# A change to a kernel

A Trainium2 kernel in raw Bass. Each change is traced through the code before it is run; then its result is given, and at the end why.

## The inputs

From the reference program:

~~~python
kernel_name = 'mk_conv_preact_d2_conv_nchw256_0f5889'
~~~

The reference program's inputs, by name, type and shape:

~~~text
x: float32 [2, 256, 96, 96]
L0_conv_w_off: float32 [27, 256, 3, 3]
L0_conv_b_off: float32 [27]
L0_conv_w_dcn: float32 [256, 256, 3, 3]
L0_conv_b_dcn: float32 [256]
L0_conv_gamma: float32 [256]
L0_conv_beta: float32 [256]
L1_conv_w_off: float32 [27, 256, 3, 3]
L1_conv_b_off: float32 [27]
L1_conv_w_dcn: float32 [256, 256, 3, 3]
L1_conv_b_dcn: float32 [256]
L1_conv_gamma: float32 [256]
L1_conv_beta: float32 [256]
L1_conv_bn_mean: float32 [256]
L1_conv_bn_var: float32 [256]
~~~

## The kernel

This version passes the check below. Parts that the changes do not touch are left out, as marked.

~~~python
import concourse.bass as bass
from concourse import mybir
from contextlib import ExitStack
F32 = mybir.dt.float32
F16 = mybir.dt.float16
I32 = mybir.dt.int32
U32 = mybir.dt.uint32
ALU = mybir.AluOpType
ACT = mybir.ActivationFunctionType
AX = mybir.AxisListType.X
P = 128
TAPS = 9
OFFS = 27
OPAD = 32
RB = 4
TILE = 128
MACRO = 4
MPX = TILE * MACRO
CORNERS = 4
PAIR = 2
SLOTS = 3
GN_EPS = 1e-5
BN_EPS = 1e-5
WRANGE = 64.0
GROUP = 8
class Shapes:
    def __init__(self, x):
        self.B, self.C, self.H, self.W = x.shape
        self.KC = self.C // P
        self.HW = self.H * self.W
        self.NB = self.H // RB
        self.BPX = RB * self.W
        self.BT = self.BPX // TILE
        self.NT = self.B * self.HW // TILE
        self.NM = self.NT // MACRO
        self.TH, self.TW = self.H + 1, self.W + 1
        self.CH = 1536 if self.HW % 3072 == 0 else 512
        self.NCH = self.HW // self.CH
        assert self.NB % 2 == 0 and self.NM % 2 == 0 and self.NCH % 2 == 0
        assert self.H == self.W and self.HW % MPX == 0 and self.BPX % TILE == 0 and self.W + 2 <= P
class Link:
    def __init__(self, eng, sem):
        self.eng, self.sem, self.at = eng, sem, 0
    def __call__(self, instruction):
        self.at += 1
        instruction.then_inc(self.sem, 1)
        self.eng.wait_ge(self.sem, self.at)
class Tools:
    def __init__(self, nc, sh, keep):
        self.nc, self.sh, self.keep = nc, sh, keep
    def sem(self, name):
        return self.keep.enter_context(self.nc.semaphore(name))
    def sb(self, name, shape, dt, stack=None):
        return (stack or self.keep).enter_context(self.nc.sbuf_tensor(name, shape, dt))
    def ps(self, name, shape, dt, stack):
        return stack.enter_context(self.nc.psum_tensor(name, shape, dt))
def open_count(t, K, eng, sem):
    i, K.opened = K.opened, K.opened + 1
    eng.dma_start(K.opening[0:1, i * P:(i + 1) * P], K.dram["ident"][0:1, :]).then_inc(sem, 16)
def newton_rsqrt(dve, link, v, root, out, tmp):
    link(dve.reciprocal(out, root))
    link(dve.tensor_tensor(tmp, out, out, ALU.mult))
    link(dve.tensor_tensor(tmp, tmp, v, ALU.mult))
    link(dve.tensor_scalar(tmp, tmp, -0.5, 1.5, ALU.mult, ALU.add))
    link(dve.tensor_tensor(out, out, tmp, ALU.mult))
def phase_constants(t, K, dram):
    nc, sh = t.nc, t.sh
    loaded, zero_ready, zeroed = t.sem("const_loaded"), t.sem("zero_ready"), t.sem("border_zeroed")
    rows = sh.TH
    with ExitStack() as st:
        zeros = t.sb("zeros", [P, 2 * sh.C], F32, st)
        block = st.enter_context(nc.Block())
        @block.vector
        def _(dve):
            dve.memset(zeros[:, :], 0.0).then_inc(zero_ready, 1)
        @block.sync
        def _(sp):
            n = 0
            for dst, src in ((K.ident, dram["ident"]), (K.gmat, dram["gmat"]), (K.fold, dram["fold"])):
                sp.dma_start(dst[:, :], src).then_inc(loaded, 16)
                n += 16
            sp.wait_ge(zero_ready, 1)
            z = 0
            for b in range(sh.B):
                tab = dram["table"][b * sh.TH * sh.TW:(b + 1) * sh.TH * sh.TW, :].rearrange(
                    "(y x) (s c) -> y x s c", x=sh.TW, c=sh.C)
                for slot, (dy, dx) in enumerate(((0, 0), (1, 0), (0, 1), (1, 1))):
                    sp.dma_start(tab[dy * sh.H, :, slot, :], zeros[0:sh.TW, 0:sh.C]).then_inc(zeroed, 16)
                    sp.dma_start(tab[1 - dy:1 - dy + sh.H, dx * sh.W, slot, :],
                                 zeros[0:sh.H, 0:sh.C]).then_inc(zeroed, 16)
                    z += 32
            sp.wait_ge(loaded, n)
            sp.wait_ge(zeroed, z)
    assert rows <= P
def phase_input_stats(t, K, x):
    nc, sh = t.nc, t.sh
    loaded = [t.sem(f"in_loaded{i}") for i in range(2)]
    used = t.sem("in_used")
    src = x.rearrange("b (k p) h w -> (b k) p (h w)", p=P)
    with ExitStack() as st:
        xin = [t.sb(f"stat_in{i}", [P, sh.CH], F32, st) for i in range(2)]
        block = st.enter_context(nc.Block())
        @block.sync
        def _(sp):
            with sp.Fori(0, sh.B * sh.KC) as bk:
                for c in range(sh.NCH):
                    sp.wait_ge(used, bk * sh.NCH + (c + 1))
                    sp.dma_start(xin[c % 2][:, :], src[bk, :, c * sh.CH:(c + 1) * sh.CH])\
                        .then_inc(loaded[c % 2], 16)
        @block.vector
        def _(dve):
            dve.sem_inc(used, 2)
            with dve.Fori(0, sh.B * sh.KC) as bk:
                for c in range(sh.NCH):
                    dve.wait_ge(loaded[c % 2], bk * (8 * sh.NCH) + 16 * (c // 2 + 1))
                    for j in range(sh.CH // 512):
                        i = dve.bn_stats(K.xstats[:, bk, c * (sh.CH // 512) + j, :],
                                         xin[c % 2][:, j * 512:(j + 1) * 512])
                    i.then_inc(used, 1)
def phase_group_norm(t, K, tag):
    nc, sh = t.nc, t.sh
# ... lines 122 to 126 left out
    with ExitStack() as st:
# ... lines 128 to 138 left out
        def _(dve):
            link = Link(dve, dve_step)
            for i in range(n):
                link(dve.bn_aggr(mv[:, i, :], K.xstats[:, i, :, :].rearrange("p a b -> p (a b)")))
            dve.tensor_copy(mean[:, :], mv[:, :, 0]).then_inc(mean_ready, 1)
            dve.wait_ge(mean_summed, 1)
            link(dve.tensor_copy(gmean[:, :], ps_mean[:, 0:n]))
            link(dve.tensor_tensor(dev[:, :], mean[:, :], gmean[:, :], ALU.subtract))
            link(dve.tensor_tensor(dev[:, :], dev[:, :], dev[:, :], ALU.mult))
            dve.tensor_tensor(dev[:, :], dev[:, :], mv[:, :, 1], ALU.add).then_inc(var_ready, 1)
            dve.wait_ge(var_summed, 1)
            dve.tensor_scalar(var[:, :], ps_var[:, 0:n], GN_EPS, None, ALU.add).then_inc(root_asked, 1)
            dve.wait_ge(root_done, 1)
            newton_rsqrt(dve, link, var[:, :], root[:, :], K.gscale[:, :], tmp[:, :])
            link(dve.tensor_tensor(tmp[:, :], gmean[:, :], K.gscale[:, :], ALU.mult))
            dve.tensor_scalar(K.gshift[:, :], tmp[:, :], -1.0, None, ALU.mult)
        @block.tensor
        def _(pe):
            pe.wait_ge(mean_ready, 1)
            pe.matmul(ps_mean[:, 0:n], K.gmat[:, :], mean[:, :], start=True, stop=True).then_inc(mean_summed, 1)
            pe.wait_ge(var_ready, 1)
            pe.matmul(ps_var[:, 0:n], K.gmat[:, :], dev[:, :], start=True, stop=True).then_inc(var_summed, 1)
        @block.scalar
        def _(act):
            act.wait_ge(root_asked, 1)
            act.activation(root[:, :], var[:, :], ACT.Sqrt).then_inc(root_done, 1)
def phase_weights(t, K, w, tag):
    nc, sh = t.nc, t.sh
# ... lines 167 to 170 left out
    with ExitStack() as st:
# ... lines 172 to 179 left out
        def _(sp):
            sp.dma_start(wd[:, :].rearrange("p (k n) -> p k n", k=sh.KC),
                         w["w_dcn"].rearrange("(k p) t o -> p k (t o)", p=P)).then_inc(wd_loaded, 16)
            sp.dma_start(wo[:, :].rearrange("p (k n) -> p k n", k=sh.KC),
                         w["w_off"].rearrange("(k p) t o -> p k (t o)", p=P)).then_inc(wo_loaded, 16)
            for j in range(sh.BT):
                sp.dma_start(K.boff[:, j, :], w["b_off"].rearrange("(a n) -> a n", a=1)
                             .to_broadcast([P, OFFS])).then_inc(small_loaded, 16)
            for i, name in enumerate(K.vec_names):
                sp.dma_start(K.vecs[:, i, :], w[name]).then_inc(small_loaded, 16)
            sp.wait_ge(small_loaded, 16 * (sh.BT + len(K.vec_names)))
        @block.vector
        def _(dve):
            link = Link(dve, dve_step)
            link(dve.memset(K.woh[:, :, :], 0.0))
            link(dve.memset(K.wol[:, :, :], 0.0))
            dve.wait_ge(wo_loaded, 16)
            dve.tensor_reduce(amax[:, 1:2], wo[:, :], AX, ALU.max, apply_absolute_value=True).then_inc(max_ready, 1)
            dve.wait_ge(wd_loaded, 16)
            dve.tensor_reduce(amax[:, 0:1], wd[:, :], AX, ALU.max, apply_absolute_value=True).then_inc(max_ready, 1)
            dve.wait_ge(max_done, 1)
            link(dve.tensor_scalar(K.unscale[:, :], gmax[:, :], 1e-30, 1.0 / WRANGE, ALU.max, ALU.mult))
            link(dve.reciprocal(inv[:, :], K.unscale[:, :]))
            link(dve.tensor_scalar(K.woh[:, :, 0:OFFS], wo3, inv[:, 1:2], None, ALU.mult))
            dve.scalar_tensor_tensor(K.wol[:, :, 0:OFFS], wo3, inv[:, 1:2], K.woh[:, :, 0:OFFS],
                                     ALU.mult, ALU.subtract)
            link(dve.tensor_scalar(K.wdh[:, :], wd[:, :], inv[:, 0:1], None, ALU.mult))
            dve.scalar_tensor_tensor(K.wdl[:, :], wd[:, :], inv[:, 0:1], K.wdh[:, :], ALU.mult, ALU.subtract)
        @block.gpsimd
        def _(pool):
            pool.wait_ge(max_ready, 2)
            pool.partition_all_reduce(gmax[:, :], amax[:, :], P, bass.bass_isa.ReduceOp.max).then_inc(max_done, 1)
def phase_prepare(t, K, x, table, tag):
    nc, sh = t.nc, t.sh
    NB, W, KC = sh.NB, sh.W, sh.KC
    HR = RB + 2
    PT = 2 * sh.BT
    CHAIN = 12
    raw_loaded = [t.sem(f"raw_loaded{i}{tag}") for i in range(2)]
    normed = t.sem(f"normed{tag}")
    high_done = t.sem(f"high_done{tag}")
    low_done = t.sem(f"low_done{tag}")
    halo_done = t.sem(f"halo_done{tag}")
    turned = t.sem(f"turned{tag}")
    staged = t.sem(f"staged{tag}")
    written = [t.sem(f"tab_written{i}{tag}") for i in range(2)]
    conv_done = t.sem(f"off_conv{tag}")
    om_copied = t.sem(f"om_copied{tag}")
    om_turned = t.sem(f"om_turned{tag}")
    om_done = t.sem(f"om_done{tag}")
    mask_exp = t.sem(f"mask_exp{tag}")
    coords = t.sem(f"coords{tag}")
    base_loaded = t.sem(f"base_loaded{tag}")
    pads = t.sem(f"pads{tag}")
    xsrc = x.rearrange("b (k p) h w -> b p k (h w)", p=P)
    tab = table.rearrange("(b y x) (s c) -> b y x s c", y=sh.TH, x=sh.TW, c=sh.C)
    with ExitStack() as st:
        raw = [t.sb(f"raw{i}{tag}", [P, KC, HR, W], F32, st) for i in range(2)]
        xn = [t.sb(f"xn{i}{tag}", [P, KC, HR, W], F32, st) for i in range(2)]
        xh = [t.sb(f"xh{i}{tag}", [P, KC, HR, W + 2], F16, st) for i in range(2)]
        xl = [t.sb(f"xl{i}{tag}", [P, KC, HR, W + 2], F16, st) for i in range(2)]
        stage = [t.sb(f"stage{i}{tag}", [W, RB, sh.C], F32, st) for i in range(2)]
        om_sb = [t.sb(f"om_sb{i}{tag}", [P, sh.BPX], F32, st) for i in range(2)]
        base = t.sb(f"base{tag}", [P, sh.NT, 2 * TAPS], F32, st)
        row_base = t.sb(f"row_base{tag}", [P, sh.NT, TAPS], F32, st)
        om = t.sb(f"om{tag}", [P, PT, OFFS], F32, st)
        mask = t.sb(f"mask{tag}", [P, PT, TAPS], F32, st)
        pos = t.sb(f"pos{tag}", [P, PT, 2 * TAPS], F32, st)
        whole = t.sb(f"whole{tag}", [P, PT, 2 * TAPS], I32, st)
        up = t.sb(f"up{tag}", [P, PT, 2 * TAPS], F32, st)
        low = t.sb(f"low{tag}", [P, PT, 2 * TAPS], F32, st)
# ... lines 251 to 253 left out
        below_m = t.sb(f"below_m{tag}", [P, PT, TAPS], F32, st)
        row = t.sb(f"row{tag}", [P, PT, TAPS], F32, st)
        ps_x = [t.ps(f"ps_x{i}{tag}", [P, RB * sh.C], F32, st) for i in range(2)]
        ps_om = [t.ps(f"ps_om{i}{tag}", [P, 512], F32, st) for i in range(2)]
        ps_ot = [t.ps(f"ps_ot{i}{tag}", [P, 512], F32, st) for i in range(2)]
        block = st.enter_context(nc.Block())
        def blocks(eng, body):
            with eng.Fori(0, sh.B) as b:
                body(b * NB, b, 0, 0, 1, HR, "top", None)
                body(b * NB + 1, b, 1, 1, 2, HR, "second", None)
                body(b * NB + 2, b, 2, 0, 2, HR, "third", None)
                with eng.Fori(0, NB // 2 - 2) as q:
                    body(b * NB + q * 2 + 3, b, q * 2 + 3, 1, 2, HR, "odd", b * (NB // 2) + q)
                    body(b * NB + q * 2 + 4, b, q * 2 + 4, 0, 2, HR, "even", b * (NB // 2) + q)
                body(b * NB + (NB - 1), b, NB - 1, 1, 2, HR - 1, "bottom", b * (NB // 2) + (NB // 2 - 2))
        @block.gpsimd
        def _(pool):
            def load(n, b, r, par, lo, hi, place, pair):
                pool.wait_ge(normed, n + 1)
                pool.dma_start(raw[par][:, :, lo:hi, :].rearrange("p k r w -> p k (r w)"),
                               xsrc[b, :, :, bass.ds(r * (RB * W) + (lo - 1) * W, (hi - lo) * W)])\
                    .then_inc(raw_loaded[par], 16)
            blocks(pool, load)
        @block.scalar
        def _(act):
            act.sem_inc(normed, 2)
            act.sem_inc(om_copied, 2)
            def copy_offsets(n, par):
                act.wait_ge(conv_done, n + 3)
                act.wait_ge(om_turned, n + 1)
                act.activation(om_sb[par][:, :], ps_om[par][:, 0:sh.BPX], ACT.Copy).then_inc(om_copied, 1)
            def exp_mask(n, pair):
                act.wait_ge(om_done, n + 3)
                act.wait_ge(coords, (pair + 1) * CHAIN)
                act.activation(mask[:, :, :], om[:, :, 2 * TAPS:3 * TAPS], ACT.Exp, scale=-1.0)\
                    .then_inc(mask_exp, 1)
            def norm(n, b, r, par, lo, hi, place, pair):
                act.wait_ge(raw_loaded[par], n * 8 + (16 - 8 * par))
                act.wait_ge(turned, n + 2)
                act.wait_ge(low_done, n + 1)
                act.nop(nofuse=True)
                for k in range(KC):
                    i = act.activation(xn[par][:, k, lo:hi, :], raw[par][:, k, lo:hi, :], ACT.Identity,
                                       bias=K.gshift[:, bass.ds(b * KC + k, 1)],
                                       scale=K.gscale[:, bass.ds(b * KC + k, 1)])
                i.then_inc(normed, 1)
                act.wait_ge(normed, n + 3)
                act.wait_ge(conv_done, n + 1)
                act.wait_ge(halo_done, n + 2)
                for k in range(KC):
                    i = act.activation(xh[par][:, k, lo:hi, 1:W + 1], xn[par][:, k, lo:hi, :], ACT.Copy)
                i.then_inc(high_done, 1)
                if place == "even":
                    exp_mask(n - 3, pair)
                if place == "bottom":
                    exp_mask(n - 2, pair)
                if place != "top":
                    copy_offsets(n - 1, 1 - par)
                if place == "bottom":
                    copy_offsets(n, par)
                    exp_mask(n, pair + 1)
            blocks(act, norm)
        @block.vector
        def _(dve):
# ... lines 318 to 327 left out
            dve.wait_ge(pads, 1)
            dve.memset(K.idx[:, sh.NT:sh.NT + MACRO, :], 0)
            dve.wait_ge(base_loaded, 32)
            def store_offsets(n, par):
                dve.wait_ge(om_turned, n + 3)
                dve.scalar_tensor_tensor(
                    om[:, par * sh.BT:(par + 1) * sh.BT, :],
                    ps_ot[par][:, 0:sh.BT * OPAD].rearrange("p (t o) -> p t o", o=OPAD)[:, :, 0:OFFS],
                    K.unscale[:, 1:2], K.boff[:, :, :], ALU.mult, ALU.add).then_inc(om_done, 1)
            ys, xs = slice(0, 2 * TAPS, 2), slice(1, 2 * TAPS, 2)
            def chain(pair, first):
                done = [first]
                def link(instruction):
                    done[0] += 1
                    instruction.then_inc(coords, 1)
                    dve.wait_ge(coords, pair * CHAIN + (CHAIN + done[0]))
                return link
            def cells(n, pair):
                link, tiles = chain(pair, 0), bass.ds(pair * PT, PT)
                dve.wait_ge(om_done, n + 3)
                link(dve.tensor_tensor(pos[:, :, :], om[:, :, 0:2 * TAPS], base[:, tiles, :], ALU.add))
                link(dve.tensor_scalar(pos[:, :, :], pos[:, :, :], -1.0, float(sh.H), ALU.max, ALU.min))
                link(dve.tensor_copy(whole[:, :, :], pos[:, :, :]))
                link(dve.tensor_tensor(up[:, :, :], whole[:, :, :], pos[:, :, :], ALU.is_gt))
                link(dve.tensor_tensor(low[:, :, :], whole[:, :, :], up[:, :, :], ALU.subtract))
                link(dve.tensor_scalar(low[:, :, :], low[:, :, :], float(sh.H - 1), None, ALU.min))
            def rows_and_weights(pair):
                link, tiles = chain(pair, CHAIN // 2), bass.ds(pair * PT, PT)
                dve.scalar_tensor_tensor(row[:, :, :], low[:, :, ys], float(sh.TW), low[:, :, xs],
                                         ALU.mult, ALU.add)
                link(dve.tensor_tensor(above[:, :, :], pos[:, :, :], low[:, :, :], ALU.subtract))
                dve.tensor_tensor(K.idx[:, tiles, :], row[:, :, :], row_base[:, tiles, :], ALU.add)
                link(dve.tensor_scalar(below[:, :, :], above[:, :, :], -1.0, 1.0, ALU.mult, ALU.add))
                dve.wait_ge(mask_exp, pair + 1)
                link(dve.tensor_scalar(mask[:, :, :], mask[:, :, :], 1.0, None, ALU.add))
                link(dve.reciprocal(mask[:, :, :], mask[:, :, :]))
                dve.tensor_tensor(below_m[:, :, :], below[:, :, ys], mask[:, :, :], ALU.mult)
                link(dve.tensor_tensor(above_m[:, :, :], above[:, :, ys], mask[:, :, :], ALU.mult))
                for corner, (wy, wx) in enumerate(((below_m, below), (above_m, below), (below_m, above),
                                                   (above_m, above))):
                    i = dve.tensor_tensor(K.wts[:, tiles, :, corner], wy[:, :, :], wx[:, :, xs], ALU.mult)
                link(i)
            def split_and_stage(n, b, r, par, lo, hi, place, pair):
                dve.wait_ge(conv_done, n + 1)
                dve.wait_ge(halo_done, n + 2)
                dve.wait_ge(low_done, n + 2)
                for buf in (xh, xl):
                    if place == "bottom":
                        dve.memset(buf[par][:, :, HR - 1:HR, :], 0.0)
                    if place == "top":
                        i = dve.memset(buf[par][:, :, 0:1, :], 0.0)
                    else:
                        i = dve.tensor_copy(buf[par][:, :, 0:2, :], buf[1 - par][:, :, HR - 2:HR, :])
                i.then_inc(halo_done, 1)
                dve.wait_ge(high_done, n + 1)
                for k in range(KC):
                    i = dve.tensor_tensor(xl[par][:, k, lo:hi, 1:W + 1], xn[par][:, k, lo:hi, :],
                                          xh[par][:, k, lo:hi, 1:W + 1], ALU.subtract)
                i.then_inc(low_done, 1)
                if place == "even":
                    dve.wait_ge(mask_exp, pair + 1)
                if place not in ("top", "second"):
                    store_offsets(n - 2, par)
                dve.wait_ge(turned, n + 3)
                dve.wait_ge(written[par], n * 32 + (16 - 32 * par))
                dve.tensor_copy(stage[par][:, :, :].rearrange("w r c -> w (r c)"), ps_x[par][0:W, :])\
                    .then_inc(staged, 1)
                if place in ("odd", "bottom"):
                    cells(n - 2, pair)
                if place in ("even", "bottom"):
                    rows_and_weights(pair)
                if place == "bottom":
                    store_offsets(n - 1, 1 - par)
                    store_offsets(n, par)
                    cells(n, pair + 1)
                    rows_and_weights(pair + 1)
            blocks(dve, split_and_stage)
        terms = [(k, tap) for k in range(KC) for tap in range(TAPS)]
        @block.tensor
        def _(pe):
            pe.sem_inc(turned, 2)
            pe.sem_inc(conv_done, 2)
            pe.sem_inc(om_turned, 2)
            pe.wait_ge(pads, 1)
            def turn_offsets(n, par):
                pe.wait_ge(om_copied, n + 3)
                pe.wait_ge(om_done, n + 1)
                for j in range(sh.BT):
                    i = pe.matmul(ps_ot[par][:, j * OPAD:(j + 1) * OPAD], om_sb[par][:, j * TILE:(j + 1) * TILE],
                                  K.fold[:, :], start=True, stop=True)
                i.then_inc(om_turned, 1)
            def turn_and_convolve(n, b, r, par, lo, hi, place, pair):
                pe.wait_ge(normed, n + 3)
                pe.wait_ge(staged, n + 1)
                for row_ in range(RB):
                    for k in range(KC):
                        at = row_ * sh.C + k * P
                        src = xn[1 - par][:, k, HR - 1, :] if row_ == 0 and place != "top" else xn[par][:, k, 1 + row_, :]
                        i = pe.transpose(ps_x[par][0:W, at:at + P], src, K.ident[:, :])
                i.then_inc(turned, 1)
                if place not in ("top", "second"):
                    turn_offsets(n - 2, par)
                pe.wait_ge(low_done, n + 3)
                pe.wait_ge(om_copied, n + 1)
                for pas, (wt, xt) in enumerate(((K.woh, xh), (K.wol, xh), (K.woh, xl))):
                    for q, (k, tap) in enumerate(terms):
                        g = q % 4
                        ky, kx = tap // 3, tap % 3
                        i = pe.matmul(ps_om[par][g * OPAD:(g + 1) * OPAD, 0:sh.BPX],
                                      wt[:, k * TAPS + tap, :],
                                      xt[par][:, k, ky:ky + RB, kx:kx + W],
                                      start=(pas == 0 and q < 4), stop=(pas == 2 and q >= len(terms) - 4))
                i.then_inc(conv_done, 1)
                if place == "bottom":
                    turn_offsets(n - 1, 1 - par)
                    turn_offsets(n, par)
            blocks(pe, turn_and_convolve)
        @block.sync
        def _(sp):
            for par in range(2):
                open_count(t, K, sp, written[par])
            for dst, name in ((base, "base"), (row_base, "row_base")):
                sp.dma_start(dst[:, :, :].rearrange("p t k -> p (t k)"), K.dram[name]).then_inc(base_loaded, 16)
            def write(n, b, r, par, lo, hi, place, pair):
                sp.wait_ge(staged, n + 3)
                for slot, (dy, dx) in enumerate(((0, 0), (1, 0), (0, 1), (1, 1))):
                    sp.dma_start(tab[b, bass.ds(r * RB + (1 - dy), RB), 1 - dx:1 - dx + W, slot, :]
                                 .rearrange("r x c -> x r c"), stage[par][:, :, :]).then_inc(written[par], 16)
            blocks(sp, write)
            for par in range(2):
                sp.wait_ge(written[par], 32 * sh.B * NB + 16)
def phase_sample(t, K, table, dst, residual, tag):
    nc, sh = t.nc, t.sh
    KC, C = sh.KC, sh.C
    SPI = 2 * TAPS
    LAG = 2
    gathered = [[t.sem(f"gathered{i}_{j}{tag}") for j in range(MACRO // PAIR)] for i in range(SLOTS)]
    idx_ready = t.sem(f"idx_ready{tag}")
    corner0 = t.sem(f"corner0{tag}")
    mixed = t.sem(f"mixed{tag}")
    sampled = t.sem(f"sampled{tag}")
    turned = t.sem(f"s_turned{tag}")
    high_done = t.sem(f"s_high{tag}")
    low_done = t.sem(f"s_low{tag}")
    convolved = t.sem(f"convolved{tag}")
    evacuated = t.sem(f"evacuated{tag}")
    finished = t.sem(f"finished{tag}")
    stored = [t.sem(f"stored{i}{tag}") for i in range(2)]
    res_loaded = [t.sem(f"res_loaded{i}{tag}") for i in range(2)] if residual is not None else None
    MPI = sh.HW // MPX
    def by_pixel(a):
        return a.rearrange("b (k p) h w -> b p k (h w)", p=P)
    with ExitStack() as st:
        G = [t.sb(f"G{i}{tag}", [P, MACRO, CORNERS * C], F32, st) for i in range(SLOTS)]
# ... lines 482 to 484 left out
        outs = [t.sb(f"outs{i}{tag}", [P, KC, MPX], F32, st) for i in range(2)]
        idxs = [t.sb(f"idxs{i}{tag}", [P, MACRO, TAPS], U32, st) for i in range(2)]
        res = [t.sb(f"res{i}{tag}", [P, KC, MPX], F32, st) for i in range(2)] if residual is not None else None
        ps_t = [t.ps(f"ps_t{i}{tag}", [P, KC, MPX], F32, st) for i in range(2)]
        ps_o = [t.ps(f"ps_o{i}{tag}", [P, KC, MPX], F32, st) for i in range(2)]
        block = st.enter_context(nc.Block())
        @block.gpsimd
        def _(pool):
            with pool.Fori(0, sh.NM // 2) as it:
                for s in range(SPI):
                    n, mp, tap, slot = it * SPI + s, s // TAPS, s % TAPS, s % SLOTS
                    if tap == 0:
                        pool.wait_ge(idx_ready, it * 2 + (mp + 1))
                    for j in range(MACRO):
                        if j % PAIR == 0:
                            pool.wait_ge(sampled, n * MACRO + (j + PAIR))
                            pool.nop(nofuse=True)
                        pool.indirect_dma_start(
                            G[slot][:, j, :], None, table,
                            bass.IndirectOffsetOnAxis(idxs[mp][:, j, tap:tap + 1], 0))\
                            .then_inc(gathered[slot][j // PAIR], 16)
        def turns(eng, body):
            for s in range(LAG):
                body(0, s, False)
            with eng.Fori(0, sh.NM // 2 - 1) as it:
                for s in range(LAG, SPI + LAG):
                    body(it, s, False)
            for s in range(LAG, SPI):
                body(sh.NM // 2 - 1, s, s == SPI - 1)
        def weight(it, s, j, corner):
            tile = it * (2 * MACRO) + (s // TAPS * MACRO + j)
            if isinstance(tile, int):
                return K.wts[:, tile:tile + 1, s % TAPS, corner]
            return K.wts[:, bass.ds(tile, 1), s % TAPS, corner]
        @block.scalar
        def _(act):
            act.sem_inc(evacuated, 2)
            def high(it, s):
                n, par = it * SPI + s, s % 2
                act.wait_ge(turned, n + 3)
                act.wait_ge(convolved, n + 1)
                act.activation(sh_[par][:, :, :], ps_t[par][:, :, :], ACT.Copy).then_inc(high_done, 1)
            def evacuate(it, mp):
                m = it * 2 + mp
                act.wait_ge(convolved, it * SPI + (mp + 1) * TAPS + 2)
                act.wait_ge(finished, m + 1)
                act.wait_ge(stored[mp], it * 16 + 16)
                for k in range(KC):
                    if residual is None:
                        i = act.activation(outs[mp][:, k, :], ps_o[mp][:, k, :], ACT.Identity,
                                           bias=K.oshift[:, k:k + 1], scale=K.oscale[:, k:k + 1])
                    else:
                        i = act.activation(outs[mp][:, k, :], ps_o[mp][:, k, :], ACT.Relu,
                                           bias=K.oshift[:, k:k + 1], scale=K.oscale[:, k:k + 1])
                i.then_inc(evacuated, 1)
            def step(it, s, last):
                n, slot, par = it * SPI + s, s % SLOTS, s % 2
                act.wait_ge(turned, n + 1)
                for j in range(MACRO):
                    if j % PAIR == 0:
                        act.wait_ge(gathered[slot][j // PAIR],
                                    it * (16 * PAIR * SPI // SLOTS) + 16 * PAIR * (s // SLOTS + 1))
                        act.nop(nofuse=True)
                    act.activation(acc[par][:, j, :], G[slot][:, j, 0:C], ACT.Copy,
                                   scale=weight(it, s, j, 0)).then_inc(corner0, 1)
                if s:
                    high(it, s - 1)
                if s in (TAPS + 1, SPI + 1):
                    evacuate(it, s // TAPS - 1)
                if last:
                    high(it, s)
                    evacuate(it, 1)
            turns(act, step)
        @block.vector
        def _(dve):
            dve.sem_inc(sampled, SLOTS * MACRO)
            dve.sem_inc(low_done, 2)
            dve.sem_inc(finished, 2)
            def stage_rows(tile, mp):
                dve.tensor_copy(idxs[mp][:, :, :], K.idx[:, tile, :]).then_inc(idx_ready, 1)
            def low(it, s):
                n, par = it * SPI + s, s % 2
                dve.wait_ge(high_done, n + 1)
                dve.tensor_tensor(sl_[par][:, :, :], ps_t[par][:, :, :], sh_[par][:, :, :], ALU.subtract)\
                    .then_inc(low_done, 1)
            def finish(it, mp):
                m = it * 2 + mp
                dve.wait_ge(evacuated, m + 3)
                if residual is None:
                    for k in range(KC):
                        i = dve.bn_stats(K.ystats[:, k, m, :], outs[mp][:, k, :])
                else:
                    dve.wait_ge(res_loaded[mp], it * 16 + 16)
                    i = dve.tensor_tensor(outs[mp][:, :, :], outs[mp][:, :, :], res[mp][:, :, :], ALU.add)
                i.then_inc(finished, 1)
            stage_rows(slice(0, MACRO), 0)
            def step(it, s, last):
                n, slot, par = it * SPI + s, s % SLOTS, s % 2
                if s % TAPS == 0:
                    dve.wait_ge(sampled, (n + SLOTS) * MACRO)
                    first = it * (2 * MACRO) + (s // TAPS + 1) * MACRO
                    stage_rows(slice(first, first + MACRO) if isinstance(first, int) else bass.ds(first, MACRO),
                               (s // TAPS + 1) % 2)
                for pair in range(MACRO // PAIR):
                    for corner in range(1, CORNERS):
                        for half in range(PAIR):
                            j = pair * PAIR + half
                            if corner == 1:
                                dve.wait_ge(corner0, n * MACRO + j + 1)
                            else:
                                dve.wait_ge(mixed, (n * (MACRO // PAIR) + pair) * (2 * PAIR)
                                            + ((corner - 2) * PAIR + half + 1))
                            dve.scalar_tensor_tensor(
                                acc[par][:, j, :], G[slot][:, j, corner * C:(corner + 1) * C],
                                weight(it, s, j, corner), acc[par][:, j, :], ALU.mult, ALU.add)\
                                .then_inc(sampled if corner == CORNERS - 1 else mixed, 1)
                if s:
                    low(it, s - 1)
                if s in (TAPS + 1, SPI + 1):
                    finish(it, s // TAPS - 1)
                if last:
                    low(it, s)
                    finish(it, 1)
            turns(dve, step)
        @block.tensor
        def _(pe):
            pe.sem_inc(turned, 2)
            pe.sem_inc(convolved, 2)
            def turn(it, s):
                n, par = it * SPI + s, s % 2
                pe.wait_ge(sampled, (n + 1 + SLOTS) * MACRO)
                pe.wait_ge(low_done, n + 1)
                for j in range(MACRO):
                    for k in range(KC):
                        i = pe.transpose(ps_t[par][:, k, j * TILE:(j + 1) * TILE],
                                         acc[par][:, j, k * P:(k + 1) * P], K.ident[:, :])
                i.then_inc(turned, 1)
            def convolve(it, s):
                n, par, mp, tap = it * SPI + s, s % 2, s // TAPS % 2, s % TAPS
                pe.wait_ge(low_done, n + 3)
                if tap == 0:
                    pe.wait_ge(evacuated, it * 2 + (s // TAPS + 1))
                for o in range(KC):
                    for k in range(KC):
                        at = (k * TAPS + tap) * C + o * P
                        for pas, (wt, xt) in enumerate(((K.wdh, sh_), (K.wdh, sl_), (K.wdl, sh_))):
                            i = pe.matmul(ps_o[mp][:, o, :], wt[:, at:at + P], xt[par][:, k, :],
                                          start=(tap == 0 and k == 0 and pas == 0),
                                          stop=(tap == TAPS - 1 and k == KC - 1 and pas == 2))
                i.then_inc(convolved, 1)
            def step(it, s, last):
                turn(it, s)
                if s:
                    convolve(it, s - 1)
                if last:
                    convolve(it, s)
            turns(pe, step)
        @block.sync
        def _(sp):
            for mp in range(2):
                open_count(t, K, sp, stored[mp])
            with sp.Fori(0, sh.B) as b:
                with sp.Fori(0, MPI // 2) as q:
                    for mp in range(2) if residual is not None else ():
                        sp.wait_ge(finished, b * MPI + q * 2 + (mp + 1))
                        sp.dma_start(res[mp][:, :, :],
                                     by_pixel(residual)[b, :, :, bass.ds(q * (2 * MPX) + mp * MPX, MPX)])\
                            .then_inc(res_loaded[mp], 16)
                    for mp in range(2):
                        sp.wait_ge(evacuated if residual is None else finished, b * MPI + q * 2 + (mp + 3))
                        sp.dma_start(by_pixel(dst)[b, :, :, bass.ds(q * (2 * MPX) + mp * MPX, MPX)],
                                     outs[mp][:, :, :]).then_inc(stored[mp], 16)
            for mp in range(2):
                sp.wait_ge(stored[mp], 16 * (sh.NM // 2) + 16)
def phase_out_scale(t, K, running, tag):
    nc, sh = t.nc, t.sh
    v = {name: K.vecs[:, i, :] for i, name in enumerate(K.vec_names)}
    un = K.unscale[:, 0:1]
    dve_step = t.sem(f"os_step{tag}")
    root_asked, root_done = t.sem(f"os_root_asked{tag}"), t.sem(f"os_root_done{tag}")
    with ExitStack() as st:
        tmp = t.sb(f"os_tmp{tag}", [P, sh.KC], F32, st)
        inv = t.sb(f"os_inv{tag}", [P, sh.KC], F32, st)
        var = t.sb(f"os_var{tag}", [P, sh.KC], F32, st)
        root = t.sb(f"os_root{tag}", [P, sh.KC], F32, st)
        block = st.enter_context(nc.Block())
        @block.vector
        def _(dve):
            link = Link(dve, dve_step)
            if not running:
                link(dve.memset(tmp[:, :], 1.0))
                dve.tensor_scalar(K.oscale[:, :], tmp[:, :], un, None, ALU.mult)
                dve.tensor_copy(K.oshift[:, :], v["b_dcn"])
                return
            dve.tensor_scalar(var[:, :], v["bn_var"], BN_EPS, None, ALU.add).then_inc(root_asked, 1)
            dve.wait_ge(root_done, 1)
            newton_rsqrt(dve, link, var[:, :], root[:, :], inv[:, :], tmp[:, :])
            link(dve.tensor_tensor(inv[:, :], inv[:, :], v["gamma"], ALU.mult))
            dve.tensor_scalar(K.oscale[:, :], inv[:, :], un, None, ALU.mult)
            link(dve.tensor_tensor(tmp[:, :], v["b_dcn"], v["bn_mean"], ALU.subtract))
            link(dve.tensor_tensor(tmp[:, :], tmp[:, :], inv[:, :], ALU.mult))
            dve.tensor_tensor(K.oshift[:, :], tmp[:, :], v["beta"], ALU.add)
        @block.scalar
        def _(act):
            if running:
                act.wait_ge(root_asked, 1)
                act.activation(root[:, :], var[:, :], ACT.Sqrt).then_inc(root_done, 1)
def phase_batch_norm(t, K, tag):
    nc, sh = t.nc, t.sh
    v = {name: K.vecs[:, i, :] for i, name in enumerate(K.vec_names)}
    dve_step = t.sem(f"bn_step{tag}")
    root_asked, root_done = t.sem(f"bn_root_asked{tag}"), t.sem(f"bn_root_done{tag}")
    with ExitStack() as st:
# ... lines 698 to 703 left out
        def _(dve):
            link = Link(dve, dve_step)
            for k in range(sh.KC):
                link(dve.bn_aggr(mv[:, k, :], K.ystats[:, k, :, :].rearrange("p a b -> p (a b)")))
            dve.tensor_scalar(var[:, :], mv[:, :, 1], BN_EPS, None, ALU.add).then_inc(root_asked, 1)
            dve.wait_ge(root_done, 1)
            newton_rsqrt(dve, link, var[:, :], root[:, :], K.bscale[:, :], tmp[:, :])
            link(dve.tensor_tensor(K.bscale[:, :], K.bscale[:, :], v["gamma"], ALU.mult))
            link(dve.tensor_tensor(tmp[:, :], mv[:, :, 0], K.bscale[:, :], ALU.mult))
            dve.tensor_tensor(K.bshift[:, :], v["beta"], tmp[:, :], ALU.subtract)
        @block.scalar
        def _(act):
            act.wait_ge(root_asked, 1)
            act.activation(root[:, :], var[:, :], ACT.Sqrt).then_inc(root_done, 1)
def phase_residual(t, K, x, y, dst, tag):
    nc, sh = t.nc, t.sh
    loaded = [t.sem(f"r_loaded{i}{tag}") for i in range(2)]
    relued = t.sem(f"r_relued{tag}")
    done = t.sem(f"r_done{tag}")
    stored = [t.sem(f"r_stored{i}{tag}") for i in range(2)]
    view = {n: a.rearrange("b (k p) h w -> b k p (h w)", p=P) for n, a in (("x", x), ("y", y), ("d", dst))}
    per = sh.KC * sh.NCH
    with ExitStack() as st:
# ... lines 727 to 731 left out
        def _(sp):
            with sp.Fori(0, sh.B) as b:
                for k in range(sh.KC):
                    for c in range(sh.NCH):
                        i, px = c % 2, slice(c * sh.CH, (c + 1) * sh.CH)
                        sp.wait_ge(done, b * per + (k * sh.NCH + c + 1))
                        sp.dma_start(yb[i][:, :], view["y"][b, k, :, px]).then_inc(loaded[i], 16)
                        sp.dma_start(xb[i][:, :], view["x"][b, k, :, px]).then_inc(loaded[i], 16)
        @block.scalar
        def _(act):
            with act.Fori(0, sh.B) as b:
                for k in range(sh.KC):
                    for c in range(sh.NCH):
                        i = c % 2
                        act.wait_ge(loaded[i], b * (per * 16) + (k * sh.NCH + c - i) * 16 + 32)
                        act.activation(yb[i][:, :], yb[i][:, :], ACT.Relu, bias=K.bshift[:, k:k + 1],
                                       scale=K.bscale[:, k:k + 1]).then_inc(relued, 1)
        @block.vector
        def _(dve):
            dve.sem_inc(done, 2)
            with dve.Fori(0, sh.B) as b:
                for k in range(sh.KC):
                    for c in range(sh.NCH):
                        i, n = c % 2, b * per + k * sh.NCH + c
                        dve.wait_ge(relued, n + 1)
                        dve.wait_ge(stored[i], b * (per * 8) + ((k * sh.NCH + c - i) * 8 + 16))
                        dve.tensor_tensor(ob[i][:, :], yb[i][:, :], xb[i][:, :], ALU.add).then_inc(done, 1)
                        dve.wait_ge(done, n + 3)
                        for j in range(sh.CH // 512):
                            q = dve.bn_stats(K.xstats[:, bass.ds(b * sh.KC + k, 1), c * (sh.CH // 512) + j, :],
                                             ob[i][:, j * 512:(j + 1) * 512])
                        q.then_inc(K.counted, 1)
        @block.gpsimd
        def _(pool):
            for i in range(2):
                open_count(t, K, pool, stored[i])
            with pool.Fori(0, sh.B) as b:
                for k in range(sh.KC):
                    for c in range(sh.NCH):
                        i, n, px = c % 2, b * per + k * sh.NCH + c, slice(c * sh.CH, (c + 1) * sh.CH)
                        pool.wait_ge(K.counted, n + 1)
                        pool.dma_start(view["d"][b, k, :, px], ob[i][:, :]).then_inc(stored[i], 16)
            for i in range(2):
                pool.wait_ge(stored[i], 8 * sh.B * per + 16)
class Kept:
    pass
def deformable_net(nc, x, layers, consts, out):
    sh = Shapes(x)
    KC, C = sh.KC, sh.C
    with ExitStack() as keep:
        t = Tools(nc, sh, keep)
        K = Kept()
        K.ident = t.sb("ident", [P, P], F32)
        K.gmat = t.sb("gmat", [P, P], F32)
        K.fold = t.sb("fold", [P, OPAD], F32)
        K.xstats = t.sb("xstats", [P, sh.B * KC, sh.HW // 512, 6], F32)
        K.ystats = t.sb("ystats", [P, KC, sh.NM, 6], F32)
        K.gscale = t.sb("gscale", [P, sh.B * KC], F32)
        K.gshift = t.sb("gshift", [P, sh.B * KC], F32)
        K.oscale = t.sb("oscale", [P, KC], F32)
        K.oshift = t.sb("oshift", [P, KC], F32)
        K.bscale = t.sb("bscale", [P, KC], F32)
        K.bshift = t.sb("bshift", [P, KC], F32)
        K.unscale = t.sb("unscale", [P, 2], F32)
        K.vecs = t.sb("vecs", [P, 5, KC], F32)
        K.boff = t.sb("boff", [P, sh.BT, OFFS], F32)
        K.wdh = t.sb("wdh", [P, KC * TAPS * C], F16)
        K.wdl = t.sb("wdl", [P, KC * TAPS * C], F16)
        K.woh = t.sb("woh", [P, KC * TAPS, OPAD], F16)
        K.wol = t.sb("wol", [P, KC * TAPS, OPAD], F16)
        K.wts = t.sb("wts", [P, sh.NT, TAPS, CORNERS], F32)
        K.idx = t.sb("idx", [P, sh.NT + MACRO, TAPS], U32)
        K.opening, K.opened = t.sb("opening", [1, 10 * P], F32), 0
        K.counted = t.sem("counted")
        table = nc.dram_tensor("table", [sh.B * sh.TH * sh.TW, CORNERS * C], F32).ap()
        y = nc.dram_tensor("conv_out", [sh.B, C, sh.H, sh.W], F32).ap()
        x1 = nc.dram_tensor("layer_out", [sh.B, C, sh.H, sh.W], F32).ap()
        dram = dict(consts, table=table)
        K.dram = dram
        phase_constants(t, K, dram)
        phase_input_stats(t, K, x)
        for layer, w in enumerate(layers):
            tag = f"_{layer}"
            src = x if layer == 0 else x1
            running = "bn_var" in w
            K.vec_names = [n for n in ("b_dcn", "gamma", "beta", "bn_mean", "bn_var") if n in w]
            phase_group_norm(t, K, tag)
            phase_weights(t, K, w, tag)
            phase_out_scale(t, K, running, tag)
            phase_prepare(t, K, src, table, tag)
            if running:
                phase_sample(t, K, table, out, src, tag)
            else:
                phase_sample(t, K, table, y, None, tag)
                phase_batch_norm(t, K, tag)
                phase_residual(t, K, src, y, x1, tag)
def kernel(**inputs):
    import numpy as np
    import concourse.bacc as bacc
    from concourse.bass_utils import run_bass_kernel_spmd
    x = np.ascontiguousarray(inputs["x"])
    B, C, H, W = x.shape
    arrays = {"x": x}
    for layer in range(2):
        pre = f"L{layer}_conv_"
        for name in ("w_off", "b_off", "w_dcn", "b_dcn", "gamma", "beta") + (("bn_mean", "bn_var") if layer else ()):
            a = np.asarray(inputs[pre + name])
            if name.startswith("w_"):
                a = a.reshape(a.shape[0], C, TAPS).transpose(1, 2, 0)
            elif name != "b_off":
                a = a.reshape(C // P, P).T
            arrays[f"l{layer}_{name}"] = np.ascontiguousarray(a)
    NT = B * H * W // TILE
    lane, tile, tap = np.arange(P)[:, None, None], np.arange(NT)[None, :, None], np.arange(TAPS)[None, None, :]
    pixel = (tile * TILE + lane) % (H * W)
    where = np.stack([pixel // W - 1 + tap // 3, pixel % W - 1 + tap % 3], axis=-1)
    arrays["base"] = where.astype(np.float32).reshape(P, NT * TAPS * 2)
    first = tile * TILE // (H * W) * ((H + 1) * (W + 1)) + (W + 1) + 1
    arrays["row_base"] = np.broadcast_to(first, (P, NT, TAPS)).astype(np.float32).reshape(P, NT * TAPS)
    chan = np.arange(P)
    arrays["ident"] = np.eye(P, dtype=np.float32)
    arrays["gmat"] = ((chan[:, None] // GROUP == chan[None, :] // GROUP) / np.float32(GROUP)).astype(np.float32)
    arrays["fold"] = (chan[:, None] % OPAD == np.arange(OPAD)[None, :]).astype(np.float32)
    nc = bacc.Bacc("TRN2", target_bir_lowering=False, num_devices=1)
    aps = {name: nc.dram_tensor(f"in_{name}", a.shape, mybir.dt.from_np(a.dtype), kind="ExternalInput").ap()
           for name, a in arrays.items()}
    out = nc.dram_tensor("out", x.shape, F32, kind="ExternalOutput").ap()
    layers = [{name[3:]: ap for name, ap in aps.items() if name.startswith(f"l{layer}_")} for layer in range(2)]
    consts = {name: aps[name] for name in ("base", "row_base", "ident", "gmat", "fold")}
    deformable_net(nc, aps["x"], layers, consts, out)
    r = run_bass_kernel_spmd(nc, [{f"in_{name}": a for name, a in arrays.items()}], core_ids=[0])
    return r.results[0]["out"]
~~~

## The check

Each version is built for the chip and then run in the instruction-level simulator with its race detector on. The run must end, and the outputs must be finite and agree with the reference within bounds. A version can fail by a data race, a semaphore race, a deadlock, NaN or inf, wrong values, a read of memory that it has not written, or a refusal by the build. The simulator fills memory that was never written with NaN and refuses most reads of bytes that still belong to an earlier tile. The race detector takes semaphore waits and drains, with what follows from them, as order. Queue order serves between TensorE's matmuls and transposes, except in the row-tile case below; on another engine it does not order a compute instruction's write after an earlier compute instruction's read, whatever the distance. It also counts as data races, when nothing orders them, two engines on one PSUM bank and 32-partition quadrant, reads included; two matmuls from different row tiles of one tiling mode into one bank and quadrant; and two Pool instructions in which different Q7 cores both read or both write the same 16 partitions, the cores being counted from each operand's start partition. A wait on an engine's compute instruction covers its earlier compute instructions. Most reads of SBUF or PSUM bytes last written under another tensor's name are refused, padding included.

## Change 1, to the kernel above

~~~diff
--- before.py
+++ after.py
@@ -17,6 +17,7 @@
 MACRO = 4
 MPX = TILE * MACRO
 CORNERS = 4
+COLUMN = 2
 PAIR = 2
 SLOTS = 3
 GN_EPS = 1e-5
@@ -33,7 +34,7 @@
         self.BT = self.BPX // TILE
         self.NT = self.B * self.HW // TILE
         self.NM = self.NT // MACRO
-        self.TH, self.TW = self.H + 1, self.W + 1
+        self.TH, self.TW = self.H + 1, self.W + 2
         self.CH = 1536 if self.HW % 3072 == 0 else 512
         self.NCH = self.HW // self.CH
         assert self.NB % 2 == 0 and self.NM % 2 == 0 and self.NCH % 2 == 0
@@ -63,10 +64,9 @@
     link(dve.tensor_tensor(tmp, tmp, v, ALU.mult))
     link(dve.tensor_scalar(tmp, tmp, -0.5, 1.5, ALU.mult, ALU.add))
     link(dve.tensor_tensor(out, out, tmp, ALU.mult))
-def phase_constants(t, K, dram):
+def phase_constants(t, K):
     nc, sh = t.nc, t.sh
     loaded, zero_ready, zeroed = t.sem("const_loaded"), t.sem("zero_ready"), t.sem("border_zeroed")
-    rows = sh.TH
     with ExitStack() as st:
         zeros = t.sb("zeros", [P, 2 * sh.C], F32, st)
         block = st.enter_context(nc.Block())
@@ -76,22 +76,21 @@
         @block.sync
         def _(sp):
             n = 0
-            for dst, src in ((K.ident, dram["ident"]), (K.gmat, dram["gmat"]), (K.fold, dram["fold"])):
+            for dst, src in ((K.ident, K.dram["ident"]), (K.gmat, K.dram["gmat"]), (K.fold, K.dram["fold"])):
                 sp.dma_start(dst[:, :], src).then_inc(loaded, 16)
                 n += 16
             sp.wait_ge(zero_ready, 1)
             z = 0
             for b in range(sh.B):
-                tab = dram["table"][b * sh.TH * sh.TW:(b + 1) * sh.TH * sh.TW, :].rearrange(
-                    "(y x) (s c) -> y x s c", x=sh.TW, c=sh.C)
-                for slot, (dy, dx) in enumerate(((0, 0), (1, 0), (0, 1), (1, 1))):
-                    sp.dma_start(tab[dy * sh.H, :, slot, :], zeros[0:sh.TW, 0:sh.C]).then_inc(zeroed, 16)
-                    sp.dma_start(tab[1 - dy:1 - dy + sh.H, dx * sh.W, slot, :],
-                                 zeros[0:sh.H, 0:sh.C]).then_inc(zeroed, 16)
-                    z += 32
+                tab = K.entries[b]
+                for y, slot in ((0, 0), (sh.H, 1)):
+                    sp.dma_start(tab[y, 1:sh.W + 1, slot, :], zeros[0:sh.W, 0:sh.C]).then_inc(zeroed, 16)
+                for col in (0, sh.W + 1):
+                    sp.dma_start(tab[:, col, :, :], zeros[0:sh.TH, :].rearrange("y (s c) -> y s c", c=sh.C))\
+                        .then_inc(zeroed, 16)
+                z += 64
             sp.wait_ge(loaded, n)
             sp.wait_ge(zeroed, z)
-    assert rows <= P
 def phase_input_stats(t, K, x):
     nc, sh = t.nc, t.sh
     loaded = [t.sem(f"in_loaded{i}") for i in range(2)]
@@ -209,7 +208,7 @@
         def _(pool):
             pool.wait_ge(max_ready, 2)
             pool.partition_all_reduce(gmax[:, :], amax[:, :], P, bass.bass_isa.ReduceOp.max).then_inc(max_done, 1)
-def phase_prepare(t, K, x, table, tag):
+def phase_prepare(t, K, x, tag):
     nc, sh = t.nc, t.sh
     NB, W, KC = sh.NB, sh.W, sh.KC
     HR = RB + 2
@@ -232,7 +231,6 @@
     base_loaded = t.sem(f"base_loaded{tag}")
     pads = t.sem(f"pads{tag}")
     xsrc = x.rearrange("b (k p) h w -> b p k (h w)", p=P)
-    tab = table.rearrange("(b y x) (s c) -> b y x s c", y=sh.TH, x=sh.TW, c=sh.C)
     with ExitStack() as st:
         raw = [t.sb(f"raw{i}{tag}", [P, KC, HR, W], F32, st) for i in range(2)]
         xn = [t.sb(f"xn{i}{tag}", [P, KC, HR, W], F32, st) for i in range(2)]
@@ -356,7 +354,8 @@
                 dve.scalar_tensor_tensor(row[:, :, :], low[:, :, ys], float(sh.TW), low[:, :, xs],
                                          ALU.mult, ALU.add)
                 link(dve.tensor_tensor(above[:, :, :], pos[:, :, :], low[:, :, :], ALU.subtract))
-                dve.tensor_tensor(K.idx[:, tiles, :], row[:, :, :], row_base[:, tiles, :], ALU.add)
+                dve.scalar_tensor_tensor(K.idx[:, tiles, :], row[:, :, :], float(COLUMN * sh.C),
+                                         row_base[:, tiles, :], ALU.mult, ALU.add)
                 link(dve.tensor_scalar(below[:, :, :], above[:, :, :], -1.0, 1.0, ALU.mult, ALU.add))
                 dve.wait_ge(mask_exp, pair + 1)
                 link(dve.tensor_scalar(mask[:, :, :], mask[:, :, :], 1.0, None, ALU.add))
@@ -389,7 +388,7 @@
                 if place not in ("top", "second"):
                     store_offsets(n - 2, par)
                 dve.wait_ge(turned, n + 3)
-                dve.wait_ge(written[par], n * 32 + (16 - 32 * par))
+                dve.wait_ge(written[par], n * 16 + (16 - 16 * par))
                 dve.tensor_copy(stage[par][:, :, :].rearrange("w r c -> w (r c)"), ps_x[par][0:W, :])\
                     .then_inc(staged, 1)
                 if place in ("odd", "bottom"):
@@ -450,12 +449,12 @@
                 sp.dma_start(dst[:, :, :].rearrange("p t k -> p (t k)"), K.dram[name]).then_inc(base_loaded, 16)
             def write(n, b, r, par, lo, hi, place, pair):
                 sp.wait_ge(staged, n + 3)
-                for slot, (dy, dx) in enumerate(((0, 0), (1, 0), (0, 1), (1, 1))):
-                    sp.dma_start(tab[b, bass.ds(r * RB + (1 - dy), RB), 1 - dx:1 - dx + W, slot, :]
+                for slot in range(COLUMN):
+                    sp.dma_start(K.entries[b, bass.ds(r * RB + (1 - slot), RB), 1:W + 1, slot, :]
                                  .rearrange("r x c -> x r c"), stage[par][:, :, :]).then_inc(written[par], 16)
             blocks(sp, write)
             for par in range(2):
-                sp.wait_ge(written[par], 32 * sh.B * NB + 16)
+                sp.wait_ge(written[par], 16 * sh.B * NB + 16)
 def phase_sample(t, K, table, dst, residual, tag):
     nc, sh = t.nc, t.sh
     KC, C = sh.KC, sh.C
@@ -501,7 +500,7 @@
                             pool.nop(nofuse=True)
                         pool.indirect_dma_start(
                             G[slot][:, j, :], None, table,
-                            bass.IndirectOffsetOnAxis(idxs[mp][:, j, tap:tap + 1], 0))\
+                            bass.IndirectOffsetOnAxis(idxs[mp][:, j, tap:tap + 1], 1))\
                             .then_inc(gathered[slot][j // PAIR], 16)
         def turns(eng, body):
             for s in range(LAG):
@@ -803,12 +802,13 @@
         K.idx = t.sb("idx", [P, sh.NT + MACRO, TAPS], U32)
         K.opening, K.opened = t.sb("opening", [1, 10 * P], F32), 0
         K.counted = t.sem("counted")
-        table = nc.dram_tensor("table", [sh.B * sh.TH * sh.TW, CORNERS * C], F32).ap()
+        table = nc.dram_tensor("table", [sh.B * sh.TH * sh.TW // 2, 2 * COLUMN * C], F32).ap()
+        K.entries = table.rearrange("r (h s c) -> (r h) s c", h=2, c=C)\
+            .rearrange("(b y x) s c -> b y x s c", y=sh.TH, x=sh.TW)
         y = nc.dram_tensor("conv_out", [sh.B, C, sh.H, sh.W], F32).ap()
         x1 = nc.dram_tensor("layer_out", [sh.B, C, sh.H, sh.W], F32).ap()
-        dram = dict(consts, table=table)
-        K.dram = dram
-        phase_constants(t, K, dram)
+        K.dram = consts
+        phase_constants(t, K)
         phase_input_stats(t, K, x)
         for layer, w in enumerate(layers):
             tag = f"_{layer}"
@@ -818,7 +818,7 @@
             phase_group_norm(t, K, tag)
             phase_weights(t, K, w, tag)
             phase_out_scale(t, K, running, tag)
-            phase_prepare(t, K, src, table, tag)
+            phase_prepare(t, K, src, tag)
             if running:
                 phase_sample(t, K, table, out, src, tag)
             else:
@@ -846,8 +846,8 @@
     pixel = (tile * TILE + lane) % (H * W)
     where = np.stack([pixel // W - 1 + tap // 3, pixel % W - 1 + tap % 3], axis=-1)
     arrays["base"] = where.astype(np.float32).reshape(P, NT * TAPS * 2)
-    first = tile * TILE // (H * W) * ((H + 1) * (W + 1)) + (W + 1) + 1
-    arrays["row_base"] = np.broadcast_to(first, (P, NT, TAPS)).astype(np.float32).reshape(P, NT * TAPS)
+    entry = tile * TILE // (H * W) * ((H + 1) * (W + 2)) + (W + 2) + 1
+    arrays["row_base"] = np.broadcast_to(entry * (COLUMN * C), (P, NT, TAPS)).astype(np.float32).reshape(P, NT * TAPS)
     chan = np.arange(P)
     arrays["ident"] = np.eye(P, dtype=np.float32)
     arrays["gmat"] = ((chan[:, None] // GROUP == chan[None, :] // GROUP) / np.float32(GROUP)).astype(np.float32)
~~~

### Trace

1. Hunks in order.
 - `COLUMN = 2` is new.
 - `TW` goes from W+1 to W+2.
 - `phase_constants` loses its `dram` argument and the `rows` assert. It zeroes two row strips and two column strips per image through `K.entries`, with `z += 64` on `zeroed`.
 - `phase_prepare` loses `table` and `tab`.
 - The `K.idx` write becomes a `scalar_tensor_tensor` with factor `COLUMN * sh.C`.
 - The `written` waits are halved, and `write` issues two DMAs instead of four.
 - The gather's axis goes from 0 to 1.
 - `table` becomes `[B*TH*TW // 2, 2*COLUMN*C]` and `K.entries` is a five-dimensional view of it.
 - `K.dram = consts`.
 - On the host, `row_base` becomes an element offset with the new width.

2. Names. `K.dram` and `K.entries` are assigned before `phase_constants(t, K)`. Printed uses of `K.dram` are "ident", "gmat", "fold", "base" and "row_base", all in `consts`. The removed `tab` is used in the printed part of `phase_prepare` only by `write`, which now names `K.entries`. `phase_sample` still receives `table`. In `kernel`, `C` comes from `x.shape`. The partly omitted phases do not take the table as an argument. No missing name appears.

3. The view. W is even because `HW % MPX == 0` with H == W, so TW is even and the division by 2 loses no row. A table row holds 4C floats. `r (h s c) -> (r h) s c` has strides 4C for r and 2C for h, which merge into one entry stride of 2C; splitting (b y x) is regular. The allocation holds exactly B·TH·TW entries of 2C floats.

4. Does an entry pair hold the four corners in the old order? The old slots were (dy,dx) = (0,0),(1,0),(0,1),(1,1). A 4C run from entry (y,x) now gives (y,x) slot 0, slot 1, then (y,x+1) slot 0, slot 1. `write` puts pixel (py,px) at row py+1-slot, column px+1. Reading entry (ly+1, lx+1), slot 0 is pixel (ly,lx), slot 1 is (ly+1,lx), and the next entry gives (ly,lx+1) and (ly+1,lx+1). `for corner, (wy, wx)` pairs weights in that order: below/below, above/below, below/above, above/above. The mapping agrees.

5. Are all entries written before the gather? Data fills slot 0 in rows 1..H and slot 1 in rows 0..H-1, columns 1..W. The strips `((0, 0), (sh.H, 1))` fill slot 0 of row 0 and slot 1 of row H for columns 1..W. `for col in (0, sh.W + 1)` fills both slots in all TH rows. Nothing is left and no two regions overlap, so layer 1 also keeps the borders. The source `zeros[0:sh.TH, :]` has H+1 rows, at most P since W+2 <= P, and the full 2C columns are memset. `sp.wait_ge(zero_ready, 1)` precedes it. Shapes are [W,C] against [W,C], and [TH,2,C] against [TH,2,C].

6. Border count: two strips plus two columns are four DMAs, 64 per image, and `z` matches. The wait is for the full total, which the Trainium skill's DMA page requires before data counts as landed.

7. `written` counts. Opening gives 16; a block adds 32 on its parity.
 - n=0, par 0 waits 16: opening only.
 - n=1, par 1 waits 16+16-16 = 16: opening only.
 - n=2 waits 48 = 16+32: block 0.
 - n=3 waits 48: block 1.
 - n=10 waits 176 = 16+5·32: blocks 0 to 8 of that parity.
 - At the end each parity has B·NB/2 blocks, 16·B·NB+16, as the final wait says.

 NB is even, so parity persists across images. Could later increments meet an early wait? The next DMAs on that parity need `staged`, which follows this wait, so each threshold is the whole total issued. `stage` is not overwritten while being read.

8. Index arithmetic. `row = ly*TW + lx`, and `row_base` is (b·TH·TW + TW + 1)·2C. The sum is ((b·TH + ly+1)·TW + lx+1)·2C, which is the element offset of the wanted entry. `pos` is clamped to [-1,H] and `low` to at most H-1, so ly+1 lies in 0..H and lx+1 in 0..W. The last read starts at entry B·TH·TW-2 and covers two entries, ending exactly at the table's end. Negative `row` values are compensated before the U32 output.

9. Does fp32 lose these larger offsets? The name indicates C=256, making the factor 512. Above 2^24 an fp32 value still holds multiples of 512 exactly while the entry number stays below 2^24. `row`, the product, the sum, `row_base` and the converting `stage_rows` copy are all such multiples. No rounding.

10. The changed Vector instruction. In `scalar_tensor_tensor(K.idx..., row, 512.0, row_base, ALU.mult, ALU.add)` the operands are SBUF [P,PT,TAPS], the start partitions are all 0, and the immediate is a float like the neighbouring `float(sh.TW)`. `row` is written by the preceding unlinked instruction, but the linked `above` between them waits for itself and covers it. `row_base` was waited for by `dve.wait_ge(base_loaded, 32)`. The next write of `row` comes after later links of this and the next chain. `K.idx` is read by `stage_rows` in a later block.

11. The gather. Axis 0 would scale the index by 4C; axis 1 of a two-dimensional table leaves nothing after it, so the scale is one element. The destination `G[slot][:, j, :]` is 4C wide, equal to a table row. Odd entries start halfway through a row and run 2C into the next; the storage is contiguous DRAM, so the bytes are those of step 4. Does a row crossing break it? The SBUF warning on running past a row concerns partitions, not a flat DRAM source. The Trainium skill does not say how axis 1 is treated; this rests on the offset being flat elements. Repeated source reads across lanes are harmless, since destinations are distinct partitions.

12. Gather ordering. The final `written` waits close `phase_prepare` before `phase_sample`. `act.wait_ge(gathered...)` consumes every gather before the table is rewritten in layer 1. The semaphore counts there are untouched.

13. Hardware rules for the new DMAs: all are SP copies with a contiguous last dim C and few descriptors, far below 65,535 per engine. SBUF and PSUM tensors are unchanged in size.

14. Weighing: the layout, borders, counts and exactness all close. The riskiest new access is the gather at a half-row element offset with axis 1. It is closed by `entry * (COLUMN * C)` with the factor `float(COLUMN * sh.C)`, plus the table's contiguous extent; the remaining doubt is a builder or simulator restriction on that axis. The forecast is that the version passes.

Verdict before the run: it passes the check (chance of passing: 84 in 100).

### Result

The version passed the check.

## Why change 1 passed

A near version failed with a data race:

~~~text
RaceCondition: Single-core race (core 0)
READ(row_0) without proper synchronization with prior op WRITE(row_0) which is DVE instruction #149, but this READ is only synchronized with DVE instructions through #148.
Prior Instruction I-914 : DVE TensorTensor out=[dt.float32@row_0_set:[[54, 128], [1, 54]]] in=[dt.float32@row_0_set:[[54, 128], [1, 54]], dt.float32@row_base_0_set:R[DVE_tmp_919][[1296, 128], [1, 54]]] op=AluOpType.add 
[cut]
~~~

From that version to this one (the hunks that bear on the fault; 11 others are left out):

~~~diff
--- before.py
+++ after.py
@@ -357,6 +355,6 @@
                                          ALU.mult, ALU.add)
                 link(dve.tensor_tensor(above[:, :, :], pos[:, :, :], low[:, :, :], ALU.subtract))
-                dve.tensor_tensor(row[:, :, :], row[:, :, :], row_base[:, tiles, :], ALU.add)
-                dve.tensor_scalar(K.idx[:, tiles, :], row[:, :, :], 1024.0, None, ALU.mult)
+                dve.scalar_tensor_tensor(K.idx[:, tiles, :], row[:, :, :], float(COLUMN * sh.C),
+                                         row_base[:, tiles, :], ALU.mult, ALU.add)
                 link(dve.tensor_scalar(below[:, :, :], above[:, :, :], -1.0, 1.0, ALU.mult, ALU.add))
                 dve.wait_ge(mask_exp, pair + 1)
@@ -848,6 +847,6 @@
     where = np.stack([pixel // W - 1 + tap // 3, pixel % W - 1 + tap % 3], axis=-1)
     arrays["base"] = where.astype(np.float32).reshape(P, NT * TAPS * 2)
-    first = tile * TILE // (H * W) * ((H + 1) * (W + 1)) + (W + 1) + 1
-    arrays["row_base"] = np.broadcast_to(first, (P, NT, TAPS)).astype(np.float32).reshape(P, NT * TAPS)
+    entry = tile * TILE // (H * W) * ((H + 1) * (W + 2)) + (W + 2) + 1
+    arrays["row_base"] = np.broadcast_to(entry * (COLUMN * C), (P, NT, TAPS)).astype(np.float32).reshape(P, NT * TAPS)
     chan = np.arange(P)
     arrays["ident"] = np.eye(P, dtype=np.float32)
~~~

The most breakable place is the index: `row` is rescaled to an element offset and combined with `row_base` on the Vector engine, which does not order a read behind its own preceding write.

The near version rewrote `row` in place with an unlinked `dve.tensor_tensor(row[:, :, :], row[:, :, :], row_base[:, tiles, :], ALU.add)` and read it in the very next instruction, `dve.tensor_scalar(K.idx[:, tiles, :], row[:, :, :], 1024.0, None, ALU.mult)`. The message names that add as I-914, DVE instruction #149, with the read synchronized only through #148, likely the linked `above` subtraction.

This version folds both into one `scalar_tensor_tensor` and moves the scale of the base to the host as `entry * (COLUMN * C)`. `row` then has one writer, and `link(dve.tensor_tensor(above[:, :, :], pos[:, :, :], low[:, :, :], ALU.subtract))` stands between it and the read. The wait inside that link covers the earlier unlinked write.

The deciding rule comes from the check and the message. The Trainium skill's VectorE page agrees: its pipeline DRAIN does not make a same-engine read-after-write safe. The layout holds as well: two adjacent entries supply the four corners in the old order, and the `written` waits match two DMAs per block.

On a chip. No chip run of this version is shown, and a pass in the simulator leaves that open.

The trace in hindsight. The forecast was right. Step 10 decided it: it noted that the linked `above` between the write and the read of `row` waits and covers the write. Step 9 is false where it says "`row`, the product, the sum, `row_base` and the converting `stage_rows` copy are all such multiples": `row` is an unscaled integer, `ly*TW + lx`, exact without being a multiple of 512, and the `stage_rows` copy goes from U32 to U32 and converts nothing; the conversion is at the output of the `scalar_tensor_tensor` that writes `K.idx`. Its factor 512 rests on reading C=256 from the kernel's name. Step 2 is false where it says "The partly omitted phases do not take the table as an argument": `phase_sample`, printed with lines 482 to 484 left out, still takes `table`. Step 11 guessed how axis 1 scales the offset and that a run may cross a table row; the pass settles both for the simulator only. Recounted, the waits of step 7 hold: 16, 16, 48, 48 and 176.

To carry over. When index arithmetic on VectorE gains a step, check that a completed wait that covers the write, or an explicit drain, stands between each unlinked write of an intermediate and the next instruction that reads it; folding the step into one instruction removes the added intermediate write altogether.
